# A change to a kernel

A Trainium2 kernel in Tile for eight cores. Each change is traced through the code before it is run; then its result is given, and at the end why.

## The inputs

From the reference program:

~~~python
kernel_name = 'mk_decoder_postln_d1_seqx_r4_d88e9d'
~~~

The reference program's inputs, by name, type and shape, before any split over the cores:

~~~text
x: bfloat16 [4, 512, 256]
ctx_1024: bfloat16 [4, 64, 256]
L0_attn_wq: bfloat16 [256, 256]
L0_attn_wk: bfloat16 [256, 256]
L0_attn_wv: bfloat16 [256, 256]
L0_attn_wo: bfloat16 [256, 256]
L0_xattn_wq: bfloat16 [256, 256]
L0_xattn_bq: bfloat16 [256]
L0_xattn_wk: bfloat16 [256, 256]
L0_xattn_bk: bfloat16 [256]
L0_xattn_wv: bfloat16 [256, 256]
L0_xattn_bv: bfloat16 [256]
L0_xattn_wo: bfloat16 [256, 256]
L0_xattn_bo: bfloat16 [256]
L0_ffn_router_w: bfloat16 [256, 8]
L0_ffn_router_b: bfloat16 [8]
L0_ffn_w1: bfloat16 [8, 256, 256]
L0_ffn_b1: bfloat16 [8, 256]
L0_ffn_w2: bfloat16 [8, 256, 256]
L0_ffn_b2: bfloat16 [8, 256]
~~~

## The kernel

This version passes the check below. Parts that the changes do not touch are left out, as marked.

~~~python
import ml_dtypes
import numpy as np
import concourse.bass as bass
import concourse.tile as tile
from concourse import mybir
F32 = mybir.dt.float32
BF16 = mybir.dt.bfloat16
ALU = mybir.AluOpType
AF = mybir.ActivationFunctionType
AX = mybir.AxisListType
PSUM = bass.MemoryType.PSUM
NEG = -30000.0
PICKED = -1.0e30
def input_shard_spec():
    return {
        "x": (("core_a", "core_b"), None, None),
        "ctx_1024": (("core_a", "core_b"), None, None),
        "L0_attn_wq": ("hbm", None),
        "L0_attn_wk": ("hbm", None),
        "L0_attn_wv": ("hbm", None),
    }
C_ID, C_CT, C_M1, C_M2, C_TRI, C_IOTA, C_RA, C_MB, C_MC, C_SB, C_SC, C_TROW = (
    0, 128, 256, 384, 512, 640, 768, 774, 779, 797, 809, 817)
C_I64 = 817 + 512
C_NI64 = C_I64 + 128
C_N = C_NI64 + 128
def _constants():
    k = np.arange(128)[:, None]
    q = np.arange(128)[None, :]
    cb = np.zeros((128, C_N), np.float32)
    cb[:, C_ID:C_ID + 128] = k == q
    cb[:, C_CT:C_CT + 128] = np.where(k > q, NEG, 0.0)
    lt = (k < q).astype(np.float32)
    cb[:, C_M1:C_M1 + 128] = np.where(k == q, -1024.0, 1.0 - lt)
    cb[:, C_M2:C_M2 + 128] = np.where(k == q, -2048.0, 2 * lt)
    cb[:, C_TRI:C_TRI + 128] = lt
    cb[:, C_IOTA:C_IOTA + 128] = q + 1
    cb[:, C_RA:C_RA + 6] = [1, -1, 0, 2, 1, 0]
    for j in range(4):
        r = 32 * j + 16
        cb[r, C_MB] = 4
        cb[r + 1, C_MB] = 512
        cb[r + 2, C_MB + 1 + j] = 4
        for g in range(2):
            cb[r, C_MC + 9 * g] = 4
            cb[r + 1, C_MC + 9 * g] = 512
            cb[r + 2, C_MC + 9 * g + 1 + 4 * g + j] = 4
    cb[:12, C_SB:C_SB + 12] = lt[:12, :12]
    cb[:8, C_SC:C_SC + 8] = lt[:8, :8]
    cb[:, C_TROW:C_TROW + 512] = np.repeat(np.arange(4), 128)
    cb[:, C_NI64:C_NI64 + 128] = np.where(k == q, -64.0, 0.0)
    cb[:, C_I64:C_I64 + 128] = np.where(k == q, 64.0, 0.0)
    cf = np.zeros((128, 512 + 128 + 16), np.float32)
    cf[:, :512] = np.arange(512)
    cf[:, 512:640] = np.eye(128)
    cf[:, 640:656] = np.repeat(np.arange(4) * 128, 4)
    qp = np.zeros((128, 4, 8, 32), np.float32)
    qp[:, :, :, 16] = np.arange(128)[:, None, None]
    qp[:, :, :, 17] = np.arange(4)[None, :, None]
    qp[:, :, :, 18] = 1
    return cb.astype(ml_dtypes.bfloat16), cf, qp.astype(ml_dtypes.bfloat16).reshape(128, 1024)
def kernel(tc, ins, outs):
    nc = tc.nc
# ... lines 64 to 67 left out
    with (
        tc.tile_pool(name="const", bufs=1) as cpool,
        tc.tile_pool(name="wts", bufs=1) as wpool,
        tc.tile_pool(name="acts", bufs=1) as apool,
        tc.tile_pool(name="work", bufs=2) as work,
        tc.tile_pool(name="ab", bufs=2, space=PSUM) as psab,
        tc.tile_pool(name="ps", bufs=2, space=PSUM) as ps,
        tc.tile_pool(name="pst", bufs=1, space=PSUM) as pst,
        tc.tile_pool(name="pso", bufs=1, space=PSUM) as pso,
    ):
        cbn, cfn, qpn = _constants()
        cb = cpool.tile([128, C_N], BF16, name="cb")
        cf = cpool.tile([128, 656], F32, name="cf")
        q_pad = apool.tile([128, 4, 8, 32], BF16, name="q_pad")
        ident = cb[:, C_ID:C_ID + 128]
        identf = cf[:, 512:640]
        ones = cpool.tile([128, 512], BF16, name="ones")
        nc.vector.memset(ones[:], 1.0)
        nhalf = cpool.tile([128, 2], F32, name="nhalf")
        nc.vector.memset(nhalf[:], -0.5)
        gm = cpool.tile([128, 8], F32, name="gm")
        nc.gpsimd.memset(gm[:], 1.0)
        nc.gpsimd.affine_select(gm[:], gm[:], pattern=[[-16, 8]], compare_op=ALU.is_ge, fill=0.0, base=0, channel_multiplier=1)
        nc.gpsimd.affine_select(gm[:], gm[:], pattern=[[16, 8]], compare_op=ALU.is_ge, fill=0.0, base=15, channel_multiplier=-1)
        oh8 = cpool.tile([8, 8, 128], BF16, name="oh8")
        nc.gpsimd.memset(oh8[:], 0.0)
        nc.gpsimd.affine_select(oh8[:], oh8[:], pattern=[[-1, 8], [0, 128]], compare_op=ALU.not_equal, fill=1.0, base=0, channel_multiplier=1)
        oh16 = cpool.tile([16, 16, 64], BF16, name="oh16")
        nc.gpsimd.memset(oh16[:], 0.0)
        nc.gpsimd.affine_select(oh16[:], oh16[:], pattern=[[-1, 16], [0, 64]], compare_op=ALU.not_equal, fill=1.0, base=0, channel_multiplier=1)
        isz = cpool.tile([128, 1], F32, name="isz")
        x_bf = apool.tile([128, 4, 256], BF16, name="x_bf")
# ... lines 100 to 102 left out
        w3 = wpool.tile([128, 3, 256], BF16, name="w3")
        for i, n in enumerate(("wq", "wk", "wv")):
            (nc.scalar, nc.sync, nc.scalar)[i].dma_start(w3[:, i, :], ins["L0_attn_" + n][:, :])
        nc.gpsimd.dma_start(q_pad[:].rearrange("p t h d -> p (t h d)"), nc.inline_tensor(qpn, name="const_qp")[:, :])
        nc.scalar.dma_start(cb[:, 128:], cbd[:, 128:])
        nc.gpsimd.dma_start(cf[:], nc.inline_tensor(cfn, name="const_f")[:, :])
        x_own = apool.tile([128, 2, 256], BF16, name="x_own")
        nc.sync.dma_start(x_own[:], ins["x"][0, bass.ds(half * 256, 256), :].rearrange("(t p) c -> p t c", p=128))
        wo = wpool.tile([128, 2, 256], BF16, name="wo")
        nc.sync.dma_start(wo[:], ins["L0_attn_wo"][:].rearrange("(t p) c -> p t c", p=128))
        xw = {}
        for n in ("wq", "wk", "wv", "wo"):
            xw[n] = wpool.tile([128, 2, 256], BF16, name="x" + n)
            nc.sync.dma_start(xw[n][:], ins["L0_xattn_" + n].rearrange("(t p) c -> p t c", p=128))
        ctx_bf = apool.tile([64, 256], BF16, name="ctx_bf")
        nc.sync.dma_start(ctx_bf[:], ins["ctx_1024"][0])
        bq = wpool.tile([128, 2], BF16, name="bq")
        bk = wpool.tile([128, 2], BF16, name="bk")
        nc.gpsimd.dma_start(bq[:], ins["L0_xattn_bq"][:].rearrange("(t p) -> p t", p=128))
        nc.gpsimd.dma_start(bk[:], ins["L0_xattn_bk"][:].rearrange("(t p) -> p t", p=128))
        bv = wpool.tile([1, 256], BF16, name="bv")
        bo = wpool.tile([1, 256], BF16, name="bo")
        nc.gpsimd.dma_start(bv[:], ins["L0_xattn_bv"][:].unsqueeze(0))
        nc.gpsimd.dma_start(bo[:], ins["L0_xattn_bo"][:].unsqueeze(0))
        rw = wpool.tile([128, 2, 8], BF16, name="rw")
        nc.gpsimd.dma_start(rw[:], ins["L0_ffn_router_w"][:].rearrange("(t p) e -> p t e", p=128))
        rb = wpool.tile([1, 8], BF16, name="rb")
        nc.gpsimd.dma_start(rb[:], ins["L0_ffn_router_b"][:].unsqueeze(0))
        b1 = wpool.tile([128, 8, 2], BF16, name="b1")
        nc.gpsimd.dma_start(b1[:], ins["L0_ffn_b1"][:].rearrange("e (t p) -> p e t", p=128))
        b2 = wpool.tile([8, 256], BF16, name="b2")
        nc.gpsimd.dma_start(b2[:], ins["L0_ffn_b2"][:, :])
        w1 = wpool.tile([128, 8, 2, 256], BF16, name="w1")
        w2 = wpool.tile([128, 8, 2, 256], BF16, name="w2")
        def transpose_to(dst, srcs, p=128):
            pt = pst.tile([128, len(srcs), 128], BF16, name="pt", tag="pt")
            for i, s in enumerate(srcs):
                nc.tensor.transpose(pt[:, i, :p], s, ident[:p, :p])
            nc.any.tensor_copy(dst, pt[:, :, :p])
        xT = apool.tile([128, 2, 512], BF16, name="xT")
        w3T = wpool.tile([128, 2, 3, 128], BF16, name="w3T")
        with tc.high_priority():
            ptx = psab.tile([128, 2, 4, 128], BF16, name="ptx", tag="ab")
            ptw = psab.tile([128, 2, 3, 128], BF16, name="ptw", tag="ab")
# ... lines 147 to 156 left out
        k_pad = apool.tile([128, 4, 8, 32], BF16, name="k_pad")
        v_aug = apool.tile([128, 4, 8, 17], BF16, name="v_aug")
        qTm = apool.tile([128, 8, 512], BF16, name="qTm", tag="bigB")
        kT = apool.tile([128, 2, 512], BF16, name="kT")
# ... lines 161 to 164 left out
        sA_all = apool.tile([128, 8, 1024], BF16, name="sA_all")
        sE_all = apool.tile([128, 8, 512], BF16, name="sE_all")
# ... lines 167 to 172 left out
        sC = [apool.tile([128, 2, 256], BF16, name=f"sC{i}") for i in range(4)]
        misc = pso.tile([128, 512], F32, name="misc")
        def keep_warm(n, after):
            for _ in range(n):
                nc.tensor.matmul(misc[:], ident, after, start=True, stop=True)
        y_all = apool.tile([128, 4, 24, 16], BF16, name="y_all")
        a_all = apool.tile([128, 4, 24, 16], F32, name="a_all", tag="bigD")
        with tc.high_priority():
            pqs = []
            for u in range(2):
                pq = psab.tile([128, 2, 512], F32, name="pq", tag="ab")
# ... lines 184 to 192 left out
        top_all = apool.tile([128, 4, 24, 8], F32, name="top_all")
        def top2(ts, lo, n):
            for t in ts:
                for f in range(lo, lo + n):
                    nc.vector.max(top_all[:, t, f, :], a_all[:, t, f, :])
        def wT(src, name):
            dst = wpool.tile([128, 2, 256], BF16, name=name)
            pt = pst.tile([128, 2, 2, 128], BF16, name="pt", tag="pt")
            for c in range(2):
                for t in range(2):
                    nc.tensor.transpose(pt[:, c, t, :], src[:, t, c * 128:(c + 1) * 128], ident)
            nc.any.tensor_copy(dst[:].rearrange("p c (t k) -> p c t k", t=2), pt[:])
            return dst
        xwT = {n: wT(xw[n], "xT" + n) for n in ("wq", "wk", "wv", "wo")}
        ctxT = apool.tile([128, 2, 64], BF16, name="ctxT")
        transpose_to(ctxT[:], [ctx_bf[:, c * 128:(c + 1) * 128] for c in range(2)], p=64)
        bqf = wpool.tile([128, 2], F32, name="bqf")
        bkf = wpool.tile([128, 2], F32, name="bkf")
        nc.vector.tensor_copy(bqf[:], bq[:])
        nc.vector.tensor_scalar(bkf[:], bk[:], 0.25, None, ALU.mult)
        kbd = apool.tile([128, 2, 8, 64], BF16, name="kbd")
        for d in range(2):
            pk = ps.tile([128, 512], F32, name="pk", tag="ps")
            for c in range(2):
                nc.tensor.matmul(pk[:, :64], xwT["wk"][:, c, d * 128:(d + 1) * 128], ctxT[:, c, :], start=(c == 0), stop=(c == 1))
            k2 = work.tile([128, 64], F32, name="k2")
            nc.scalar.activation(k2[:], pk[:, :64], AF.Identity, bias=bkf[:, d:d + 1], scale=0.25)
            nc.gpsimd.tensor_tensor(kbd[:, d], k2[:].unsqueeze(1).to_broadcast([128, 8, 64]), gm[:].unsqueeze(2).to_broadcast([128, 8, 64]), ALU.mult)
        vbd = apool.tile([128, 8, 2, 17], BF16, name="vbd")
# ... lines 222 to 224 left out
        pv = ps.tile([128, 512], F32, name="pv", tag="ps")
# ... lines 226 to 234 left out
        rwf = wpool.tile([128, 2, 8], F32, name="rwf")
        rbf = wpool.tile([1, 8], F32, name="rbf")
        b1f = wpool.tile([128, 8, 2], F32, name="b1f")
# ... lines 238 to 240 left out
        rank_row = nc.inline_tensor(np.array([[1.0] * 8] + [[0.0] * 8] * 7, dtype="float32"), name="is_rank0")
        flag = apool.tile([8, 1], F32, name="flag")
        nc.sync.dma_start(flag[:], rank_row[bass.ds(pid, 1), :].rearrange("a p -> p a"))
        qs = apool.tile([128, 4, 8], F32, name="qs")
        with tc.high_priority():
            for u in range(2):
                t0 = 2 * u
                top2((t0, t0 + 1), 0, 16)
                keep = work.tile([128, 2, 16, 16], BF16, name="keep")
# ... lines 250 to 252 left out
        def transposed_qk(g):
            ptk = (psab if g == 0 else pst).tile([128, 4, 128], BF16, name="ptk", tag="ab" if g == 0 else "pt")
# ... lines 255 to 258 left out
            ptq = (ps if g == 0 else pst).tile([128, 4, 128], BF16, name="ptq", tag="ps" if g == 0 else "pt")
# ... lines 260 to 272 left out
        late = work.tile([128, 1], F32, name="late")
# ... lines 274 to 277 left out
        keepv = work.tile([128, 4, 8, 16], BF16, name="keepv")
        nc.vector.tensor_tensor(keepv[:], a_all[:, :, 16:24], top_all[:, :, 16:24, 1:2].to_broadcast([128, 4, 8, 16]), ALU.is_ge)
        nc.vector.tensor_tensor(v_aug[:, :, :, 0:16], y_all[:, :, 16:24], keepv[:], ALU.mult)
        km = apool.tile([128, 8], F32, name="km")
        nc.vector.tensor_tensor(qs[:], top_all[:, :, 0:8, 0], top_all[:, :, 0:8, 1], ALU.add)
        nc.vector.tensor_reduce(km[:], top_all[:, :, 8:16, 0].rearrange("p t h -> p h t"), AX.X, ALU.max)
        pk8 = ps.tile([128, 512], F32, name="pk8", tag="ps")
        nc.tensor.transpose(pk8[:8, :128], km[:], identf)
        kmx = apool.tile([8, 1], F32, name="kmx")
        nc.vector.tensor_reduce(kmx[:], pk8[:8, :128], AX.X, ALU.max)
        kdiag = apool.tile([8, 8], F32, name="kdiag")
        nc.vector.tensor_scalar(kdiag[:], identf[:8, :8], kmx[:], None, ALU.mult)
        onef = cpool.tile([128, 128], F32, name="onef")
        nc.vector.memset(onef[:], 1.0)
        pkb = ps.tile([128, 512], F32, name="pkb", tag="ps")
        nc.tensor.matmul(pkb[:, :8], onef[0:8, :], kdiag[:], start=True, stop=True)
        bound = apool.tile([128, 4, 8], F32, name="bound")
        nc.vector.tensor_tensor(bound[:], qs[:], pkb[:, :8].unsqueeze(1).to_broadcast([128, 4, 8]), ALU.mult)
        ones128 = ones[:, 0:128]
        eps = cpool.tile([128, 2], F32, name="eps")
        nc.gpsimd.memset(eps[:, 0:1], -1e-30)
        nc.gpsimd.memset(eps[:, 1:2], 1e-30)
        mone = cpool.tile([128, 4], F32, name="mone")
        nc.gpsimd.memset(mone[:], -1.0)
        m64 = cpool.tile([128, 1], F32, name="m64")
        nc.gpsimd.memset(m64[:], -64.0)
        i64 = cb[:, C_I64:C_I64 + 128]
        ni64 = cb[:, C_NI64:C_NI64 + 128]
        causal_t = cb[:, C_CT:C_CT + 128]
        o_own = apool.tile([128, 4, 128], BF16, name="o_own")
        cnt = [misc[:, 32 * g:32 * g + 32].rearrange("p (t h x) -> p t h x", t=4, h=4) for g in range(2)]
        pos = [misc[:, 64 + 68 * i:132 + 68 * i].rearrange("p (t d) -> p t d", t=4) for i in range(4)]
        hard = apool.tile([128, 2, 4, 4], BF16, name="hard")
        state = {}
        def scores(pr, masked):
            pc = ps.tile([128, 2, 256], F32, name="pc", tag="ps")
            for i in range(2):
                h = 2 * pr + i
                g = h // 4
                pa = psab.tile([128, 1024], F32, name="pa", tag="ab")
                for c, dst in ((0, pa[:, 0:512]), (1, pa[:, 512:896]), (3, pa[:, 896:1024]), (2, pc[:, i, :])):
                    nc.tensor.matmul(dst, kT[:, g, c * 128:(c + 1) * 128], qTm[:, h, c * 128:512], start=(c < 2 or (c == 2 and i == 0)), stop=False, skip_group_check=True)
                    nc.tensor.matmul(dst[:, 0:128], ident, causal_t, start=False, stop=True, skip_group_check=True)
                if masked:
                    nc.tensor.matmul(pa[:, 512:1024], i64, sA[h][:, 512:1024], start=False, stop=True, skip_group_check=True)
                    nc.tensor.matmul(pa[:, 0:512], ni64, sR[h][:], start=False, stop=True, skip_group_check=True)
                yield i, h, pa
            if masked:
                nc.tensor.matmul(pc[:].rearrange("p a b -> p (a b)"), i64, sC[pr][:].rearrange("p a b -> p (a b)"), start=False, stop=True, skip_group_check=True)
            yield 2, None, pc
        sR = {}
        def rank(pr):
            for i in range(2):
                h = 2 * pr + i
                rk = ps.tile([128, 512], F32, name="rk", tag="ps")
                nc.tensor.matmul(rk[:], cb[:, C_M1:C_M1 + 128], sA[h][:, 0:512], start=True, stop=False)
                nc.tensor.matmul(rk[:], cb[:, C_M2:C_M2 + 128], sE[h], start=False, stop=False)
                nc.tensor.matmul(rk[:, 128:512], ones128, sA[h][:, 512:896], start=False, stop=False)
                nc.tensor.matmul(rk[:, 384:512], ones128, sA[h][:, 896:1024], start=False, stop=False)
                nc.tensor.matmul(rk[:, 256:512], ones128, sC[pr][:, i, :], start=False, stop=False)
                nc.tensor.matmul(rk[:], ones128, cb[:, C_TROW:C_TROW + 512], start=False, stop=True)
                sR[h] = work.tile([128, 512], BF16, name="sR", bufs=4)
                nc.scalar.activation(sR[h][:], rk[:], AF.Sign)
        def signs(pr):
            for i, h, p in scores(pr, False):
                if i < 2:
                    nc.scalar.activation(sA[h][:, 64:1024], p[:, 64:1024], AF.Sign, bias=eps[:, 0:1])
                    nc.vector.tensor_scalar(sE[h][:, 64:512], p[:, 64:512], 0.0, 0.5, ALU.is_ge, ALU.subtract)
                else:
                    nc.scalar.activation(sC[pr][:], p[:], AF.Sign, bias=eps[:, 0:1])
        def exps(pr):
            eC = work.tile([128, 2, 256], BF16, name="eC")
            eA = []
            for i, h, p in scores(pr, True):
                if i < 2:
                    e = work.tile([128, 1024], BF16, name="eA", bufs=4)
                    nc.scalar.activation(e[:], p[:], AF.Exp, bias=m64[:])
                    eA.append(e)
                else:
                    nc.scalar.activation(eC[:], p[:], AF.Exp, bias=m64[:])
            state[pr] = (eA, eC)
        def chunk(a, c_, i, c, t):
            if c == 0:
                return a[:, 128 * t:128 * t + 128]
            if c == 1:
                return a[:, 512 + 128 * (t - 1):512 + 128 * t]
            if c == 3:
                return a[:, 896:1024]
            return c_[:, i, 128 * (t - 2):128 * (t - 1)]
        def count(pr):
            for i in range(2):
                h = 2 * pr + i
                g, j = h // 4, h % 4
                for t in range(4):
                    dst = cnt[g][:, t, j, :]
                    nc.tensor.matmul(dst, sA[h][:, 128 * t:128 * t + 128], cb[:, C_RA:C_RA + 2], start=True, stop=False)
                    nc.tensor.matmul(dst, sE[h][:, 128 * t:128 * t + 128], cb[:, C_RA + 2:C_RA + 4], start=False, stop=(t == 0))
                    for c in range(1, t + 1):
                        nc.tensor.matmul(dst, chunk(sA[h], sC[pr], i, c, t), cb[:, C_RA + 4:C_RA + 6], start=False, stop=(c == t))
        def finish(pr):
            eA, eC = state.pop(pr)
            for i in range(2):
# ... lines 380 to 382 left out
                for t in range(4):
                    for c in range(t + 1):
                        nc.tensor.matmul(po[:, t, :], chunk(pA, eC, i, c, t), v_aug[:, c, h, :], start=(c == 0), stop=(c == t))
                pos_ = work.tile([128, 4, 17], F32, name="pos_")
                nc.scalar.activation(pos_[:], po, AF.Copy)
                rd = work.tile([128, 4], F32, name="rd")
                nc.gpsimd.tensor_tensor(rd[:], pos_[:, :, 16], mone[:], ALU.pow)
                nc.gpsimd.tensor_tensor(o_own[:, :, 16 * h:16 * h + 16], pos_[:, :, 0:16], rd[:].unsqueeze(2).to_broadcast([128, 4, 16]), ALU.mult)
        def flags(g):
            ct = work.tile([128, 4, 4], F32, name="ct")
            fl = work.tile([128, 4, 4], F32, name="fl")
            f2 = work.tile([128, 4, 4], F32, name="f2")
            bd = cf[:, 640:656].rearrange("p (t h) -> p t h", t=4)
            nc.vector.tensor_tensor(ct[:], cnt[g][:, :, :, 0], bd, ALU.add)
            nc.vector.tensor_tensor(fl[:], cnt[g][:, :, :, 1], ct[:], ALU.add)
            nc.vector.tensor_scalar(fl[:], fl[:], 0.0, None, ALU.is_lt)
            nc.vector.scalar_tensor_tensor(fl[:], ct[:], 0.0, fl[:], ALU.is_gt, ALU.max)
            nc.vector.tensor_scalar(f2[:], bound[:, :, 4 * g:4 * g + 4], 312.0, None, ALU.is_gt)
            nc.vector.tensor_tensor(hard[:, g], fl[:], f2[:], ALU.max)
        def search(name, H, n, heads, kcols, tri_c, groups, pst, tg, pst2, tg2):
            nk = kcols // 128
            pp = pst.tile([128, 512], F32, name="pp", tag=tg)
            nc.tensor.matmul(pp[:n, 0:1], H, ones[:, 0:1], start=True, stop=True)
            tot = work.tile([n, 128], BF16, name="tot" + name)
            nc.vector.tensor_copy(tot[:], pp[:n, 0:1].to_broadcast([n, 128]))
            pp2 = pst.tile([128, 512], F32, name="pp2", tag=tg)
            nc.tensor.matmul(pp2[:, :n], cb[:, C_TRI:C_TRI + 128], H, start=True, stop=False)
            nc.tensor.matmul(pp2[:, :n], tot[:], cb[:n, tri_c:tri_c + n], start=False, stop=True)
            slot = work.tile([128, n], BF16, name="slot" + name)
            nc.vector.scalar_tensor_tensor(slot[:], pp2[:, :n], 1.0, H, ALU.add, ALU.mult)
            G = work.tile([128, n, 128], BF16, name="G" + name, bufs=1)
            nc.vector.tensor_tensor(G[:], cb[:, C_IOTA:C_IOTA + 128].unsqueeze(1).to_broadcast([128, n, 128]), slot[:].unsqueeze(2).to_broadcast([128, n, 128]), ALU.is_equal)
            yield
            ng = len(groups)
            ph = pst.tile([128, 2, 128], F32, name="phq", tag=tg)
            for gi, g in enumerate(groups):
                for j in range(4):
                    cols = [(i, t) for i, (t, h) in enumerate(heads) if h == 4 * g + j]
                    for a, (i, t) in enumerate(cols):
                        nc.tensor.matmul(ph[32 * j:32 * j + 32, gi, :], q_pad[:, t, 4 * g + j, :], G[:, i, :], start=(a == 0), stop=(a == len(cols) - 1))
            qh = work.tile([128, 2, 128], BF16, name="qh" + name)
            nc.scalar.activation(qh[:, :ng], ph[:, :ng], AF.Copy, scale=0.25)
            nh = 4 * ng
            mc = C_MB if ng == 1 else C_MC
            pm_ = pst.tile([128, 512], F32, name="pmeta", tag=tg)
            for gi in range(ng):
                nc.tensor.matmul(pm_[:, :1 + nh], qh[:, gi, :], cb[:, mc + 9 * gi:mc + 9 * gi + 1 + nh], start=(gi == 0), stop=(gi == ng - 1))
            meta = work.tile([128, 9], F32, name="meta" + name)
            nc.vector.tensor_copy(meta[:, :1 + nh], pm_[:, :1 + nh])
            qb = work.tile([128, 1], F32, name="qb" + name)
            nc.vector.tensor_scalar(qb[:], meta[:, 0:1], 1e25, 5e24, ALU.mult, ALU.add)
            ramp = work.tile([128, kcols], F32, name="ramp" + name, bufs=1)
            nc.scalar.activation(ramp[:, :kcols], cf[:, :kcols], AF.Identity, bias=qb[:], scale=-1e25)
            psh = pst.tile([128, 512], F32, name="psh", tag=tg)
            for gi, g in enumerate(groups):
                nc.tensor.matmul(psh[:, :kcols], qh[:, gi, :], kT[:, g, :kcols], start=(gi == 0), stop=(gi == ng - 1))
            s = work.tile([128, kcols], F32, name="s" + name, bufs=1)
            nc.vector.tensor_tensor(s[:, :kcols], psh[:, :kcols], ramp[:, :kcols], ALU.min)
            yield
            buf = work.tile([128, kcols], F32, name="buf" + name, bufs=1)
            top = work.tile([128, 8, 8], F32, name="top" + name)
            for r in range(8):
                src = s if r == 0 else buf
                nc.vector.max(top[:, r, :], src[:, :kcols])
                nc.vector.match_replace(buf[:, :kcols], top[:, r, :], src[:, :kcols], PICKED)
                if r == 0:
                    nm = work.tile([128, 1], F32, name="nm" + name)
                    nc.vector.tensor_scalar(nm[:], top[:, 0, 0:1], -1.0, None, ALU.mult)
                    p = work.tile([128, kcols], BF16, name="p" + name, bufs=1)
                    nc.scalar.activation(p[:, :kcols], s[:, :kcols], AF.Exp, bias=nm[:])
                if r % 2 == 1:
                    yield
            den = work.tile([128, 1], F32, name="den" + name)
            pm = work.tile([128, kcols], BF16, name="pm" + name, bufs=1)
            nc.vector.scalar_tensor_tensor(pm[:, :kcols], buf[:, :kcols], PICKED * 0.5, p[:, :kcols], ALU.is_lt, ALU.mult, accum_out=den[:])
            pt = pst2.tile([128, 4, 128], BF16, name="pt", tag=tg2)
            for c in range(nk):
                nc.tensor.transpose(pt[:, c, :], pm[:, c * 128:(c + 1) * 128], ident)
            pmT = work.tile([128, 4, 128], BF16, name="pmT" + name, bufs=1)
            nc.scalar.activation(pmT[:, :nk], pt[:, :nk], AF.Copy)
            hs = work.tile([128, 8], F32, name="hs" + name)
            nc.vector.reciprocal(den[:], den[:])
            nc.vector.tensor_scalar(hs[:, :nh], meta[:, 1:1 + nh], den[:], None, ALU.mult)
            pv = pst2.tile([128, 8, 16], F32, name="pvh", tag=tg2)
            h0 = 4 * groups[0]
            for c in range(nk):
                nc.tensor.matmul(pv[:, :nh, :], pmT[:, c, :], v_aug[:, c, h0:h0 + nh, 0:16], start=(c == 0), stop=(c == nk - 1))
            oh_ = work.tile([128, 8, 16], BF16, name="oh" + name)
            nc.vector.tensor_tensor(oh_[:, :nh, :], pv[:, :nh, :], hs[:, :nh].unsqueeze(2).to_broadcast([128, nh, 16]), ALU.mult)
            sc = work.tile([128, kcols], BF16, name="sc" + name, bufs=1)
            nc.gpsimd.tensor_scalar(sc[:, :kcols], cf[:, :kcols], meta[:, 0:1], None, ALU.is_equal)
            pad = pst2.tile([128, 4, 8, 16], F32, name="pad", tag=tg2)
            for t in sorted({t for t, _ in heads}):
                nc.tensor.matmul(pad[:, t, :nh, :], sc[:, 128 * t:128 * t + 128], oh_[:, :nh, :], start=True, stop=True)
            hm_ = hard[:].bitcast(mybir.dt.uint16)
            for g in groups:
                for t in sorted({t for t, _ in heads}):
                    gi = 4 * (g - groups[0])
                    nc.vector.copy_predicated(
                        o_own[:, t, 64 * g:64 * g + 64].rearrange("p (h d) -> p h d", h=4),
                        hm_[:, g, t, :].unsqueeze(2).to_broadcast([128, 4, 16]),
                        pad[:, t, gi:gi + 4, :])
            yield
        def step(*its):
            for it in its:
                next(it, None)
        hB = [[(t, 4 * g + j) for t in (1, 2, 3) for j in range(4)] for g in range(2)]
        hC = [(0, h) for h in range(8)]
        nc.vector.tensor_copy(w1[:, 0, 0, 0:1], kT[:, 0, 0:1])
        nc.vector.tensor_copy(w2[:, 0, 0, 0:1], kT[:, 0, 0:1])
        nc.sync.dma_start(w1[:], ins["L0_ffn_w1"][:].rearrange("e (t p) h -> p e t h", p=128))
        nc.sync.dma_start(w2[:], ins["L0_ffn_w2"][:].rearrange("e (t p) h -> p e t h", p=128))
        signs(0)
        transposed_qk(1)
        signs(1)
        count(0)
        count(1)
        flags(0)
        sB0 = search("B0", hard[:, 0, 1:4, :].rearrange("p t h -> p (t h)"), 12, hB[0], 512, C_SB, (0,), pst, "pt", pst, "pt")
        step(sB0)
        signs(2)
        step(sB0)
        signs(3)
        count(2)
        count(3)
        flags(1)
        sB1 = search("B1", hard[:, 1, 1:4, :].rearrange("p t h -> p (t h)"), 12, hB[1], 512, C_SB, (1,), pst, "pt", ps, "ps")
        hardC = apool.tile([128, 8], BF16, name="hardC")
        nc.vector.tensor_copy(hardC[:].rearrange("p (g h) -> p g h", g=2), hard[:, :, 0, :])
        sC_ = search("Cx", hardC[:], 8, hC, 128, C_SC, (0, 1), pst, "pt", pst, "pt")
        step(sB1)
        step(sB1)
# ... lines 515 to 517 left out
        for pr in range(4):
# ... lines 519 to 521 left out
            finish(pr)
        for it in (sB0, sC_, sB1):
            for _ in range(8):
                step(it)
        oT_own = apool.tile([128, 512], BF16, name="oT_own")
        transpose_to(oT_own[:].rearrange("p (t k) -> p t k", t=4), [o_own[:, t, :] for t in range(4)])
        oT_all = apool.tile([128, 8, 512], BF16, name="oT_all", tag="bigB")
        with tc.collective(replica_groups=[list(range(8))], shared_outs=[oT_all[:]], sems=1) as cc:
            inc = cc.remote_dma_broadcast_einops(oT_all[:], oT_own[:], remote_sem=cc.sems[0], repeat="R p f -> S p R f")
            cc.wait_inc(cc.sems[0], inc, acquire=[oT_all[:]])
        oT = apool.tile([128, 2, 256], BF16, name="oT")
# ... lines 533 to 536 left out
        def layernorm(y, dst, dst2=None):
            st = work.tile([128, 6], F32, name="st")
            mv = work.tile([128, 2], F32, name="mv")
            nc.vector.bn_stats(st[:], y)
            nc.vector.bn_aggr(mv[:], st[:])
            rs = work.tile([128, 1], F32, name="rs")
            nc.vector.tensor_scalar(rs[:], mv[:, 1:2], 1e-5, None, ALU.add)
            nc.gpsimd.tensor_tensor(rs[:], rs[:], nhalf[:, 0:1], ALU.pow)
            nc.vector.tensor_scalar(dst, y, mv[:, 0:1], rs[:], ALU.subtract, ALU.mult)
            if dst2 is not None:
                nc.vector.tensor_scalar(dst2, y, mv[:, 0:1], rs[:], ALU.subtract, ALU.mult)
        x1 = apool.tile([128, 2, 256], F32, name="x1")
        x1b = apool.tile([128, 2, 256], BF16, name="x1b")
        keep_warm(9, oT_own[:])
        for t in range(2):
            pa = ps.tile([128, 512], F32, name="pa1", tag="ps")
            for c in range(2):
                nc.tensor.matmul(pa[:, :256], oT[:, c, t * 128:(t + 1) * 128], woT[:, c, :], start=(c == 0), stop=(c == 1))
            y1 = work.tile([128, 256], F32, name="y1")
# ... lines 556 to 558 left out
        x1T = apool.tile([128, 2, 256], BF16, name="x1T")
        pt1 = pst.tile([128, 2, 2, 128], BF16, name="pt1", tag="pt")
# ... lines 561 to 565 left out
        q2T = apool.tile([128, 2, 256], BF16, name="q2T")
        for d in range(2):
            pq2 = ps.tile([128, 512], F32, name="pq2", tag="ps")
# ... lines 569 to 574 left out
        m2T = apool.tile([16, 256], BF16, name="m2T")
        ptm = pst.tile([128, 2, 128], BF16, name="ptm", tag="pt")
        for t in range(2):
            psr = psab.tile([128, 2, 512], F32, name="psr", tag="ab")
            for d in range(2):
                nc.tensor.matmul(psr[:, d, :], q2T[:, d, t * 128:(t + 1) * 128], kbd[:, d].rearrange("p a b -> p (a b)"), start=True, stop=True)
            mx = work.tile([128, 16], F32, name="mx")
            for d in range(2):
                nc.vector.tensor_reduce(mx[:, 8 * d:8 * d + 8], psr[:, d, :].rearrange("p (a b) -> p a b", a=8), AX.X, ALU.max)
            mb = work.tile([128, 16], BF16, name="mb")
# ... lines 585 to 588 left out
        p2 = apool.tile([128, 8, 256], BF16, name="p2", tag="bigC")
        for pr2 in range(4):
            psc = (psab if pr2 % 2 == 0 else ps).tile([128, 2, 256], F32, name="psc", tag=("ab", "ps")[pr2 % 2])
# ... lines 592 to 597 left out
        o2 = apool.tile([128, 2, 256], BF16, name="o2")
        po2s = [pool_.tile([128, 16, 17], F32, name="po2", tag=tag_) for pool_, tag_ in ((psab, "ab"), (ps, "ps"))]
# ... lines 600 to 602 left out
        o2T = apool.tile([128, 2, 256], BF16, name="o2T")
        pt2 = pst.tile([128, 2, 2, 128], BF16, name="pt2", tag="pt")
        keep_warm(3, p2[:, 6:8].rearrange("p a b -> p (a b)"))
        for t in range(2):
            rd2 = work.tile([128, 16], F32, name="rd2")
# ... lines 608 to 613 left out
        x2 = apool.tile([128, 2, 256], F32, name="x2")
        for t in range(2):
            pa = ps.tile([128, 512], F32, name="pa2", tag="ps")
# ... lines 617 to 619 left out
            y1 = work.tile([128, 256], F32, name="y1")
# ... lines 621 to 623 left out
        x2Tf = apool.tile([128, 2, 256], F32, name="x2Tf")
        x2T = apool.tile([128, 2, 256], BF16, name="x2T")
        ptf = psab.tile([128, 2, 256], F32, name="ptf", tag="ab")
# ... lines 627 to 633 left out
        pl = ps.tile([128, 2, 8], F32, name="pl", tag="ps")
        t8 = apool.tile([128, 2, 8], F32, name="t8")
# ... lines 636 to 641 left out
        df = apool.tile([128, 2], F32, name="df")
        nc.vector.tensor_tensor(df[:], t8[:, :, 1], t8[:, :, 0], ALU.subtract)
        e2 = apool.tile([128, 2], F32, name="e2")
        nc.scalar.activation(e2[:], df[:], AF.Exp)
        gl = apool.tile([128, 2], F32, name="gl")
        nc.scalar.activation(gl[:], e2[:], AF.Gelu)
        g12 = apool.tile([128, 2, 2], F32, name="g12")
        oh = apool.tile([128, 2, 2, 8], F32, name="oh")
# ... lines 650 to 655 left out
        wm = apool.tile([128, 2, 8], F32, name="wm")
        nc.vector.tensor_tensor(wm[:], oh[:, 0], oh[:, 1], ALU.add)
        wmb = apool.tile([128, 2, 8], BF16, name="wmb")
        nc.vector.tensor_scalar(wmb[:], wm[:], 320.0, None, ALU.min)
        sums_p = ps.tile([8, 2], F32, name="sums_p", tag="ps")
# ... lines 661 to 663 left out
        sums = apool.tile([8, 2], F32, name="sums")
        nc.vector.tensor_copy(sums[:], sums_p[:])
        wmT = [apool.tile([8, 256], BF16, name=f"wmT{i}") for i in range(2)]
        def mask_rows(i):
            ptw_ = pst.tile([128, 2, 128], BF16, name="ptw_", tag="pt")
            for t in range(2):
                nc.tensor.transpose(ptw_[:8, t, :], wmb[:, t, :], ident)
            nc.vector.tensor_copy(wmT[i][:].rearrange("p (t k) -> p t k", t=2), ptw_[:8])
        mask_rows(0)
        all_sums = apool.tile([8, 8, 2], F32, name="all_sums")
# ... lines 674 to 676 left out
        pf = [ps.tile([128, 512], F32, name=f"pf{t}", tag="ps") for t in range(2)]
        hms, wbs = {}, {}
        def mask_bc(e):
            pb = pst.tile([128, 2, 256], F32, name="pb", tag="pt")
            for i in range(2):
                nc.tensor.matmul(pb[:, i, :], oh8[:, e + i, :], wmT[1 if e == 0 else 0][:], start=True, stop=True)
            wbs[e] = work.tile([128, 2, 256], BF16, name="wb", bufs=4)
            (nc.scalar.copy if e == 2 else nc.vector.tensor_copy)(wbs[e][:], pb[:])
        def expert_in(e):
            xin = work.tile([128, 2, 2, 256], BF16, name="xin", tag="eA", bufs=4)
            for i in range(2):
                nc.vector.tensor_tensor(xin[:, i], x2T[:], wbs[e][:, i, :].unsqueeze(1).to_broadcast([128, 2, 256]), ALU.mult)
            ph = psab.tile([128, 2, 2, 256], F32, name="ph", tag="ab")
            hh = work.tile([128, 2, 2, 256], BF16, name="hh")
            hms[e] = work.tile([128, 2, 2, 256], BF16, name="hmt", tag="eA", bufs=4)
# ... lines 692 to 698 left out
        def expert_out(e):
            for t in range(2):
                tk = slice(t * 128, (t + 1) * 128)
                for i in range(2):
                    for hc in range(2):
                        nc.tensor.matmul(pf[t][:, :256], hms[e][:, i, hc, tk], w2[:, e + i, hc, :], start=(e == 2 and i == 0 and hc == 0), stop=(e == 0 and i == 1 and hc == 1))
# ... lines 705 to 710 left out
        tot = apool.tile([8, 2], F32, name="tot")
# ... lines 712 to 724 left out
        fin = [apool.tile([128, 256], BF16, name=f"fin{t}") for t in range(2)]
        every = [apool.tile([128, 8, 256], BF16, name=f"every{t}", tag=("bigC", "bigD")[t]) for t in range(2)]
        for t in range(2):
            y1 = work.tile([128, 256], F32, name="y1")
# ... lines 729 to 740 left out
~~~

## The check

Each version is built for the chip and then run in the instruction-level simulator with its race detector on. The run must end, and the outputs must be finite and agree with the reference within bounds. A version can fail by a data race, a semaphore race, a deadlock, NaN or inf, wrong values, a read of memory that it has not written, or a refusal by the build. The simulator fills memory that was never written with NaN and refuses most reads of bytes that still belong to an earlier tile. Tile gives a tile its slot at its first write; tiles of one tag take their slots in the order in which the code first writes them, while other ready work may be reordered; a deadlock over slots is found when the kernel is built. The race detector takes semaphore waits and drains, with what follows from them, as order. Queue order serves between TensorE's matmuls and transposes, except in the row-tile case below; on another engine it does not order a compute instruction's write after an earlier compute instruction's read, whatever the distance. It also counts as data races, when nothing orders them, two engines on one PSUM bank and 32-partition quadrant, reads included; two matmuls from different row tiles of one tiling mode into one bank and quadrant; and two Pool instructions in which different Q7 cores both read or both write the same 16 partitions, the cores being counted from each operand's start partition. A wait on an engine's compute instruction covers its earlier compute instructions. Most reads of SBUF or PSUM bytes last written under another tensor's name are refused, padding included.

## Change 1, to the kernel above

~~~diff
--- before.py
+++ after.py
@@ -10,7 +10,11 @@
 AX = mybir.AxisListType
 PSUM = bass.MemoryType.PSUM
 NEG = -30000.0
-PICKED = -1.0e30
+PICKED = -1.0e37
+BIG = 1.0e30
+DROP_B = 40
+DROP_C = 32
+SLOTS = 128
 def input_shard_spec():
     return {
         "x": (("core_a", "core_b"), None, None),
@@ -20,8 +24,8 @@
         "L0_attn_wv": ("hbm", None),
     }
 C_ID, C_CT, C_M1, C_M2, C_TRI, C_IOTA, C_RA, C_MB, C_MC, C_SB, C_SC, C_TROW = (
-    0, 128, 256, 384, 512, 640, 768, 774, 779, 797, 809, 817)
-C_I64 = 817 + 512
+    0, 128, 256, 384, 512, 640, 768, 774, 780, 798, 810, 818)
+C_I64 = 818 + 512
 C_NI64 = C_I64 + 128
 C_N = C_NI64 + 128
 def _constants():
@@ -38,22 +42,24 @@
     cb[:, C_RA:C_RA + 6] = [1, -1, 0, 2, 1, 0]
     for j in range(4):
         r = 32 * j + 16
-        cb[r, C_MB] = 4
-        cb[r + 1, C_MB] = 512
-        cb[r + 2, C_MB + 1 + j] = 4
+        cb[r, C_MB] = -4
+        cb[r + 1, C_MB] = -512
+        cb[r + 2, C_MB + 1 + j] = -4
+        cb[r + 3, C_MB + 5] = -2
         for g in range(2):
-            cb[r, C_MC + 9 * g] = 4
-            cb[r + 1, C_MC + 9 * g] = 512
-            cb[r + 2, C_MC + 9 * g + 1 + 4 * g + j] = 4
+            cb[r, C_MC + 9 * g] = -4
+            cb[r + 1, C_MC + 9 * g] = -512
+            cb[r + 2, C_MC + 9 * g + 1 + 4 * g + j] = -4
     cb[:12, C_SB:C_SB + 12] = lt[:12, :12]
     cb[:8, C_SC:C_SC + 8] = lt[:8, :8]
     cb[:, C_TROW:C_TROW + 512] = np.repeat(np.arange(4), 128)
     cb[:, C_NI64:C_NI64 + 128] = np.where(k == q, -64.0, 0.0)
     cb[:, C_I64:C_I64 + 128] = np.where(k == q, 64.0, 0.0)
-    cf = np.zeros((128, 512 + 128 + 16), np.float32)
+    cf = np.zeros((128, 512 + 128 + 16 + 512), np.float32)
     cf[:, :512] = np.arange(512)
     cf[:, 512:640] = np.eye(128)
     cf[:, 640:656] = np.repeat(np.arange(4) * 128, 4)
+    cf[:, 656:] = 511 - np.arange(512)
     qp = np.zeros((128, 4, 8, 32), np.float32)
     qp[:, :, :, 16] = np.arange(128)[:, None, None]
     qp[:, :, :, 17] = np.arange(4)[None, :, None]
@@ -77,7 +83,7 @@
     ):
         cbn, cfn, qpn = _constants()
         cb = cpool.tile([128, C_N], BF16, name="cb")
-        cf = cpool.tile([128, 656], F32, name="cf")
+        cf = cpool.tile([128, 1168], F32, name="cf")
         q_pad = apool.tile([128, 4, 8, 32], BF16, name="q_pad")
         ident = cb[:, C_ID:C_ID + 128]
         identf = cf[:, 512:640]
@@ -95,7 +101,9 @@
         oh16 = cpool.tile([16, 16, 64], BF16, name="oh16")
         nc.gpsimd.memset(oh16[:], 0.0)
         nc.gpsimd.affine_select(oh16[:], oh16[:], pattern=[[-1, 16], [0, 64]], compare_op=ALU.not_equal, fill=1.0, base=0, channel_multiplier=1)
-        isz = cpool.tile([128, 1], F32, name="isz")
+        lr = cpool.tile([128, 1], F32, name="lr")
+        nc.gpsimd.memset(lr[:], 1.0)
+        nc.gpsimd.affine_select(lr[:], lr[:], pattern=[[0, 1]], compare_op=ALU.is_ge, fill=0.0, base=-64 - DROP_C, channel_multiplier=1)
         x_bf = apool.tile([128, 4, 256], BF16, name="x_bf")
         cbd = nc.inline_tensor(cbn, name="const_bf")
         nc.scalar.dma_start(cb[:, :128], cbd[:, :128])
@@ -307,7 +315,8 @@
         o_own = apool.tile([128, 4, 128], BF16, name="o_own")
         cnt = [misc[:, 32 * g:32 * g + 32].rearrange("p (t h x) -> p t h x", t=4, h=4) for g in range(2)]
         pos = [misc[:, 64 + 68 * i:132 + 68 * i].rearrange("p (t d) -> p t d", t=4) for i in range(4)]
-        hard = apool.tile([128, 2, 4, 4], BF16, name="hard")
+        hb = apool.tile([128, 2, 2, 4, 4], BF16, name="hb")
+        hard, bad = hb[:, 0], hb[:, 1]
         state = {}
         def scores(pr, masked):
             pc = ps.tile([128, 2, 256], F32, name="pc", tag="ps")
@@ -391,14 +400,20 @@
         def flags(g):
             ct = work.tile([128, 4, 4], F32, name="ct")
             fl = work.tile([128, 4, 4], F32, name="fl")
-            f2 = work.tile([128, 4, 4], F32, name="f2")
             bd = cf[:, 640:656].rearrange("p (t h) -> p t h", t=4)
             nc.vector.tensor_tensor(ct[:], cnt[g][:, :, :, 0], bd, ALU.add)
             nc.vector.tensor_tensor(fl[:], cnt[g][:, :, :, 1], ct[:], ALU.add)
+            nc.vector.tensor_scalar(hard[:, g, 1:4], ct[:, 1:4], 0.0, None, ALU.is_gt)
             nc.vector.tensor_scalar(fl[:], fl[:], 0.0, None, ALU.is_lt)
-            nc.vector.scalar_tensor_tensor(fl[:], ct[:], 0.0, fl[:], ALU.is_gt, ALU.max)
-            nc.vector.tensor_scalar(f2[:], bound[:, :, 4 * g:4 * g + 4], 312.0, None, ALU.is_gt)
-            nc.vector.tensor_tensor(hard[:, g], fl[:], f2[:], ALU.max)
+            nc.vector.scalar_tensor_tensor(hard[:, g, 0], ct[:, 0], 0.0, fl[:, 0], ALU.is_gt, ALU.max)
+            nc.gpsimd.tensor_copy(q_pad[:, 1:4, 4 * g:4 * g + 4, 19], ct[:, 1:4])
+            tb = work.tile([128, 4, 4], F32, name="tb")
+            nc.gpsimd.tensor_scalar(tb[:], bound[:, :, 4 * g:4 * g + 4], 312.0, None, ALU.is_gt)
+            t2 = work.tile([128, 4, 4], F32, name="t2")
+            nc.gpsimd.tensor_scalar(t2[:, 1:4], ct[:, 1:4], 2.0 * DROP_B, None, ALU.is_gt)
+            nc.gpsimd.tensor_tensor(t2[:, 1:4], t2[:, 1:4], fl[:, 1:4], ALU.add)
+            nc.gpsimd.tensor_scalar(t2[:, 0], hard[:, g, 0], lr[:], None, ALU.mult)
+            nc.gpsimd.tensor_tensor(bad[:, g], tb[:], t2[:], ALU.add)
         def search(name, H, n, heads, kcols, tri_c, groups, pst, tg, pst2, tg2):
             nk = kcols // 128
             pp = pst.tile([128, 512], F32, name="pp", tag=tg)
@@ -421,40 +436,54 @@
                     for a, (i, t) in enumerate(cols):
                         nc.tensor.matmul(ph[32 * j:32 * j + 32, gi, :], q_pad[:, t, 4 * g + j, :], G[:, i, :], start=(a == 0), stop=(a == len(cols) - 1))
             qh = work.tile([128, 2, 128], BF16, name="qh" + name)
-            nc.scalar.activation(qh[:, :ng], ph[:, :ng], AF.Copy, scale=0.25)
+            nc.scalar.activation(qh[:, :ng], ph[:, :ng], AF.Copy, scale=-0.25)
             nh = 4 * ng
+            nm_ = nh + 3 - ng
             mc = C_MB if ng == 1 else C_MC
             pm_ = pst.tile([128, 512], F32, name="pmeta", tag=tg)
             for gi in range(ng):
-                nc.tensor.matmul(pm_[:, :1 + nh], qh[:, gi, :], cb[:, mc + 9 * gi:mc + 9 * gi + 1 + nh], start=(gi == 0), stop=(gi == ng - 1))
+                nc.tensor.matmul(pm_[:, :nm_], qh[:, gi, :], cb[:, mc + 9 * gi:mc + 9 * gi + nm_], start=(gi == 0), stop=(gi == ng - 1))
             meta = work.tile([128, 9], F32, name="meta" + name)
-            nc.vector.tensor_copy(meta[:, :1 + nh], pm_[:, :1 + nh])
-            qb = work.tile([128, 1], F32, name="qb" + name)
-            nc.vector.tensor_scalar(qb[:], meta[:, 0:1], 1e25, 5e24, ALU.mult, ALU.add)
-            ramp = work.tile([128, kcols], F32, name="ramp" + name, bufs=1)
-            nc.scalar.activation(ramp[:, :kcols], cf[:, :kcols], AF.Identity, bias=qb[:], scale=-1e25)
+            nc.vector.tensor_copy(meta[:, :nm_], pm_[:, :nm_])
+            rev = cf[:, 656 + 512 - kcols:656 + 512]
             psh = pst.tile([128, 512], F32, name="psh", tag=tg)
             for gi, g in enumerate(groups):
-                nc.tensor.matmul(psh[:, :kcols], qh[:, gi, :], kT[:, g, :kcols], start=(gi == 0), stop=(gi == ng - 1))
+                nc.tensor.matmul(psh[:, :kcols], qh[:, gi, :], kT[:, g, :kcols][:, ::-1], start=(gi == 0), stop=(gi == ng - 1))
             s = work.tile([128, kcols], F32, name="s" + name, bufs=1)
-            nc.vector.tensor_tensor(s[:, :kcols], psh[:, :kcols], ramp[:, :kcols], ALU.min)
+            p = work.tile([128, kcols], BF16, name="p" + name, bufs=1)
+            msk = work.tile([128, 40], F32, name="msk" + name)
+            if ng == 1:
+                rounds = DROP_B // 8
+                mm = work.tile([128, kcols], F32, name="mm" + name, bufs=1)
+                nc.gpsimd.tensor_scalar(mm[:], rev, meta[:, 0:1], -2.0, ALU.is_gt, ALU.mult)
+                sg = work.tile([128, kcols], F32, name="sg" + name, bufs=1)
+                nc.scalar.activation(sg[:], psh[:, :kcols], AF.Sign, bias=eps[:, 0:1], scale=-1.0)
+                nc.gpsimd.tensor_tensor(sg[:], sg[:], mm[:], ALU.add)
+                nc.vector.tensor_scalar(msk[:, :DROP_B], cf[:, :DROP_B], meta[:, nm_ - 1:nm_], -3e38, ALU.is_ge, ALU.mult)
+                nc.scalar.activation(p[:], psh[:, :kcols], AF.Exp, scale=-1.0)
+                nc.vector.scalar_tensor_tensor(s[:], sg[:], BIG, psh[:, :kcols], ALU.mult, ALU.min)
+            else:
+                rounds = DROP_C // 8
+                qb = work.tile([128, 1], F32, name="qb" + name)
+                nc.vector.tensor_scalar(qb[:], meta[:, 0:1], 1e28, 5e27, ALU.mult, ALU.add)
+                ramp = work.tile([128, kcols], F32, name="ramp" + name, bufs=1)
+                nc.scalar.activation(ramp[:], rev, AF.Identity, bias=qb[:], scale=-1e28)
+                nc.vector.tensor_scalar(msk[:, :DROP_C], cf[:, 63:63 + DROP_C], meta[:, 0:1], -3e38, ALU.is_ge, ALU.mult)
+                nc.scalar.activation(p[:], psh[:, :kcols], AF.Exp, scale=-1.0)
+                nc.vector.tensor_tensor(s[:], psh[:, :kcols], ramp[:], ALU.min)
             yield
             buf = work.tile([128, kcols], F32, name="buf" + name, bufs=1)
-            top = work.tile([128, 8, 8], F32, name="top" + name)
-            for r in range(8):
+            top = work.tile([128, 5, 8], F32, name="top" + name)
+            for r in range(rounds):
                 src = s if r == 0 else buf
-                nc.vector.max(top[:, r, :], src[:, :kcols])
-                nc.vector.match_replace(buf[:, :kcols], top[:, r, :], src[:, :kcols], PICKED)
-                if r == 0:
-                    nm = work.tile([128, 1], F32, name="nm" + name)
-                    nc.vector.tensor_scalar(nm[:], top[:, 0, 0:1], -1.0, None, ALU.mult)
-                    p = work.tile([128, kcols], BF16, name="p" + name, bufs=1)
-                    nc.scalar.activation(p[:, :kcols], s[:, :kcols], AF.Exp, bias=nm[:])
-                if r % 2 == 1:
-                    yield
+                nc.vector.max(top[:, r, :], src[:])
+                nc.vector.tensor_tensor(top[:, r, :], top[:, r, :], msk[:, 8 * r:8 * r + 8], ALU.add)
+                nc.vector.match_replace(buf[:], top[:, r, :], src[:], PICKED)
+            yield
             den = work.tile([128, 1], F32, name="den" + name)
             pm = work.tile([128, kcols], BF16, name="pm" + name, bufs=1)
-            nc.vector.scalar_tensor_tensor(pm[:, :kcols], buf[:, :kcols], PICKED * 0.5, p[:, :kcols], ALU.is_lt, ALU.mult, accum_out=den[:])
+            nc.vector.scalar_tensor_tensor(pm[:][:, ::-1], buf[:], -1e24, p[:], ALU.is_gt, ALU.mult, accum_out=den[:])
+            nc.vector.tensor_scalar(den[:], den[:], 1e-37, None, ALU.max)
             pt = pst2.tile([128, 4, 128], BF16, name="pt", tag=tg2)
             for c in range(nk):
                 nc.tensor.transpose(pt[:, c, :], pm[:, c * 128:(c + 1) * 128], ident)
@@ -474,7 +503,7 @@
             pad = pst2.tile([128, 4, 8, 16], F32, name="pad", tag=tg2)
             for t in sorted({t for t, _ in heads}):
                 nc.tensor.matmul(pad[:, t, :nh, :], sc[:, 128 * t:128 * t + 128], oh_[:, :nh, :], start=True, stop=True)
-            hm_ = hard[:].bitcast(mybir.dt.uint16)
+            hm_ = hb[:].bitcast(mybir.dt.uint16)[:, 0]
             for g in groups:
                 for t in sorted({t for t, _ in heads}):
                     gi = 4 * (g - groups[0])
@@ -523,6 +552,54 @@
         for it in (sB0, sC_, sB1):
             for _ in range(8):
                 step(it)
+        pfb = pst.tile([128, 512], F32, name="pfb", tag="pt")
+        nc.tensor.matmul(pfb[0:1, 0:64], ones[:, 0:1], hb[:].rearrange("p a g t h -> p (a g t h)"), start=True, stop=True)
+        acc = apool.tile([1, 4], F32, name="acc")
+        fb = pfb[0:1, 0:64].rearrange("p (a g t h) -> p a g t h", a=2, g=2, t=4)
+        dmy = work.tile([1, 32], F32, name="dmy")
+        d12 = dmy[:, 0:12].rearrange("p (t h) -> p t h", t=3)
+        nc.scalar.activation(d12, fb[:, 0, 0, 1:4], AF.Copy, accum_out=acc[:, 0:1])
+        nc.scalar.activation(d12, fb[:, 0, 1, 1:4], AF.Copy, accum_out=acc[:, 1:2])
+        nc.scalar.activation(dmy[:, 0:8].rearrange("p (g h) -> p g h", g=2), fb[:, 0, :, 0], AF.Copy, accum_out=acc[:, 2:3])
+        nc.scalar.activation(dmy[:], pfb[0:1, 32:64], AF.Copy, scale=1000.0, accum_out=acc[:, 3:4])
+        nc.gpsimd.tensor_scalar(acc[:], acc[:], SLOTS + 0.5, None, ALU.is_gt)
+        nc.gpsimd.tensor_tensor(acc[:, 0:2], acc[:, 0:2], acc[:, 2:4], ALU.add)
+        need = apool.tile([1, 1], mybir.dt.int32, name="need")
+        nc.gpsimd.tensor_tensor(acc[:, 2:3], acc[:, 0:1], acc[:, 1:2], ALU.add)
+        nc.gpsimd.tensor_copy(need[:], acc[:, 2:3])
+        too_many = nc.values_load(need[0:1, 0:1], min_val=0, max_val=4, skip_runtime_bounds_check_because="a count, compared only")
+        with tc.If(too_many > 0):
+            for t in range(4):
+                n, nk = 128 * (t + 1), t + 1
+                for h in range(8):
+                    psd = psab.tile([128, 512], F32, name="psd", tag="ab")
+                    nc.tensor.matmul(psd[:, :n], qTm[:, h, 128 * t:128 * t + 128], kT[:, h // 4, :n], start=True, stop=True)
+                    sd = work.tile([128, 512], F32, name="sB0", bufs=1)
+                    nc.vector.tensor_copy(sd[:, :n], psd[:, :n])
+                    nc.gpsimd.affine_select(sd[:, :n], sd[:, :n], pattern=[[-1, n]], compare_op=ALU.is_ge, fill=-BIG, base=128 * t, channel_multiplier=1)
+                    bd_ = work.tile([128, 512], F32, name="bufB0", bufs=1)
+                    td = work.tile([128, 8, 8], F32, name="td")
+                    for r in range(8):
+                        src = sd if r == 0 else bd_
+                        nc.vector.max(td[:, r, :], src[:, :n])
+                        nc.vector.match_replace(bd_[:, :n], td[:, r, :], src[:, :n], PICKED)
+                    nm = work.tile([128, 1], F32, name="nm")
+                    nc.vector.tensor_scalar(nm[:], td[:, 0, 0:1], -1.0, None, ALU.mult)
+                    pd = work.tile([128, 512], BF16, name="pB0", bufs=1)
+                    nc.scalar.activation(pd[:, :n], sd[:, :n], AF.Exp, bias=nm[:])
+                    den = work.tile([128, 1], F32, name="dend")
+                    pmd = work.tile([128, 512], BF16, name="pmB0", bufs=1)
+                    nc.vector.scalar_tensor_tensor(pmd[:, :n], bd_[:, :n], PICKED * 0.5, pd[:, :n], ALU.is_lt, ALU.mult, accum_out=den[:])
+                    nc.vector.reciprocal(den[:], den[:])
+                    ptd = pst.tile([128, 4, 128], BF16, name="ptd", tag="pt")
+                    for c in range(nk):
+                        nc.tensor.transpose(ptd[:, c, :], pmd[:, c * 128:(c + 1) * 128], ident)
+                    pmT = work.tile([128, 4, 128], BF16, name="pmTB0", bufs=1)
+                    nc.scalar.activation(pmT[:, :nk], ptd[:, :nk], AF.Copy)
+                    pvd = ps.tile([128, 512], F32, name="pvd", tag="ps")
+                    for c in range(nk):
+                        nc.tensor.matmul(pvd[:, 0:16], pmT[:, c, :], v_aug[:, c, h, 0:16], start=(c == 0), stop=(c == nk - 1))
+                    nc.vector.tensor_scalar(o_own[:, t, 16 * h:16 * h + 16], pvd[:, 0:16], den[:], None, ALU.mult)
         oT_own = apool.tile([128, 512], BF16, name="oT_own")
         transpose_to(oT_own[:].rearrange("p (t k) -> p t k", t=4), [o_own[:, t, :] for t in range(4)])
         oT_all = apool.tile([128, 8, 512], BF16, name="oT_all", tag="bigB")
~~~

### Trace

1. The hunks in order.
 - Constants: `PICKED` becomes -1e37; `BIG`, `DROP_B`, `DROP_C`, `SLOTS` are new.
 - `cb` offsets from `C_MC` move by one; metadata columns change sign and gain one; `cf` grows to 1168 columns.
 - `isz` goes; `lr` arrives, written by Pool.
 - `hard` becomes a view of `hb`, beside `bad`.
 - `flags` writes `hard`, `q_pad` column 19 and `bad`.
 - `search` uses negated, reversed scores and drops the smallest positives; it has fewer yields.
 - `hm_` is taken from `hb`.
 - After the searches: a count in `pfb` (tag "pt"), `acc`, `need`, and a `tc.If` with a dense fallback on tags "ab", "pt", "ps" and several work tags.

2. Offsets. `C_MB` 774 now needs six columns (0 to 5), ending at 780 = `C_MC`. Two groups of nine end at 798 = `C_SB`; +12 is 810, +8 is 818, +512 is `C_I64`. For one group `nm_` = 4+3-1 = 6; for two it is 8+3-2 = 9. `meta` has nine columns, so both fit.

3. Metadata signs. `scale=-0.25` times -4 gives position p; -0.25 times -512 gives 128t; row r+2 gives 1. Row r+3 gives -0.25·ct·-2 = ct/2. The sign flips cancel.

4. What is ct/2? `cnt` column 0 sums ±1 over t+1 chunks: 2P - 128(t+1), and `bd` adds 128t. So ct = 2(P-64), and ct/2 is the number of positive scores beyond 64. In bf16, even integers up to 256 are exact, and ct above 80 sets `bad`.

5. Does `q_pad` column 19 spoil the scores? It joins columns 16 to 18, which already hold nonzero numbers in the `qh` that multiplies `kT`; the old product is right only where the key padding is zero. The lines that fill `k_pad` are left out. `transposed_qk(1)` comes before `flags(1)` in code, so its reads of `q_pad` precede the Pool write, and Tile tracks that dependency. In `search`, the `ph` matmul follows the write.

6. Search B, values. Column i holds key 511-i with -score. `sg` is +1 for a positive score, else -1, and future keys get -2 more. `s = min(sg*1e30, -score)` leaves -score only for valid positives; all others are at or below -1e30. With ct/2 = 3, `msk` is zero at indices 0 to 2 and -3e38 at 3 to 39. Round 0 takes the eight largest; entries 3 to 7 become about -3e38, match nothing and replace nothing. Rounds 1 to 4 are fully masked. `buf > -1e24` then keeps P-3 = 64 keys. At ct/2 = 40, five rounds drop exactly 40. -1e30 plus -3e38 stays finite.

7. Empty slots in B. Zero queries give psh = 0, sign -1 and nothing kept, so den is 0. The new floor 1e-37 gives reciprocal 1e37; `hs` = 0 times that is 0. No NaN arises here.

8. Search C. `rev` starts at 656+384 and runs 127 to 0. The ramp is 1e28·(pos+0.5-rev): at least 5e27 for valid keys, at most -5e27 for future ones. `cf[:, 63:95]` is 63 to 94; for pos = 64 one entry is active, for pos = 95 thirty-two are. Rows from 96 up have `lr` = 1 (base -96) and set `bad` where hard. The limit fits.

9. Exponent without a maximum: `exp(score)` with bound at most 312·0.25 = 78 is near 7e33, inside fp32 and bf16. Larger bounds go to the fallback.

10. Engines and memory. All Pool operands added are in SBUF; PSUM is read by ScalarE and VectorE only, and each VectorE instruction has at most one PSUM tensor. `psh` is read by ScalarE (Sign, Exp) and VectorE: one bank, two engines. These are accesses of one Tile tensor, and Tile serialises same-bank pairs, which closes the collision the Trainium skill's PSUM page warns of. The added Pool operands start at partition 0, so among them the same cores touch the same partitions.

11. Reversed views: `kT[...][:, ::-1]` as moving operand and `pm[:][:, ::-1]` as output. The steps are -1 within one row. The Trainium skill's VectorE page names step ±1 as a condition of its faster modes. It does not give a rule for a moving operand with a negative step; nothing printed forbids it.

12. Who writes `hb` before `pfb` reads all 64 columns? Each `flags(g)` writes `hard[:, g, 1:4]`, `hard[:, g, 0]` and the whole of `bad[:, g]`, with `t2` filled in both parts. Both g run, so every byte is written. `acc` gets its four columns from four `accum_out`s before Pool reads it. `need` is written before `values_load`.

13. Yields. The old `search` had seven, the new has four: G, s, rounds, end. Could a step run the last part, with `copy_predicated` into `o_own`, before `finish` overwrites it? Printed steps before the loop: two for `sB0`, two for `sB1`; both stop after `s`. The eight steps per search after the loop exhaust each. Lines 515 to 517 and 519 to 521 are left out and must at least issue ranks and exps; a fourth step there would reorder that write. The printed lines do not show one, so the question stays as residual risk.

14. Slots. At each yield the last "pt" tile (`pp2`, `psh` or `pad`) has all its readers already issued, so the "pt" slot is not held across generators. The fallback's `sB0`, `bufB0`, `pB0`, `pmB0`, `pmTB0` share search tags with equal shapes, and `sB0` is exhausted before. `psd`, `ptd` and `pvd` are consumed within an iteration. `qTm` is read inside the If before `oT_all` takes tag "bigB"; the order of writes agrees.

15. Fallback values. t = 0 uses n = 128, t = 3 uses n = 512. `affine_select` keeps 128t+p-k ≥ 0; eight rounds pick 64. In short rows the picked -1e30 entries have exp 0. `pmd` is read only up to nk·128 = n. `o_own` is overwritten for all t, h. Counts above 128.5 or any `bad` make `need` positive.

16. Space: `cf` adds 2 KiB; `mm` and `sg` add 8 KiB against 4 KiB of removed `ramp`; the rest is small. The full total cannot be formed from the printed lines. `isz` has no printed user.

17. Weighing. The arithmetic, the bounds and the coverage of `hb` all close. The riskiest new access is the earlier `copy_predicated` into `o_own`; the eight-step loop after `finish` is the printed line that places it. Left over are hidden steps and the negative-step operand. The forecast is a pass, with wrong values as the main alternative.

Verdict before the run: it passes the check (chance of passing: 66 in 100).

### Result

The version passed the check.

## Why change 1 passed

A near version read memory that it had not written, or went out of bounds:

~~~text
concourse.bass_interp.WorkerFailure: Worker process crashed during simulation: 1 (exit code 1), 2 (exit code 1), 3 (exit code 1), 4 (exit code 1), 5 (exit code 1), 6 (exit code 1), 7 (exit code 1), 8 (exit code 1)
Worker 1 raised RuntimeError: Attempt to read data for sbuf tensor metaCx_886 (id: 113) accessed memory that's partially uninitialized
(The other workers' errors are in this exception's `raised`, and on stderr.)
~~~

From that version to this one:

~~~diff
--- before.py
+++ after.py
@@ -439,5 +439,5 @@
             nc.scalar.activation(qh[:, :ng], ph[:, :ng], AF.Copy, scale=-0.25)
             nh = 4 * ng
-            nm_ = nh + 2 - ng
+            nm_ = nh + 3 - ng
             mc = C_MB if ng == 1 else C_MC
             pm_ = pst.tile([128, 512], F32, name="pmeta", tag=tg)
~~~

The place is the width `nm_`. For search Cx, `groups` is `(0, 1)`, so `ng` is 2, `nh` is 8 and `nm_ = nh + 3 - ng` is 9. `nc.vector.tensor_copy(meta[:, :nm_], pm_[:, :nm_])` then fills columns 0 to 8. The later `meta[:, 1:1 + nh]` reads columns 1 to 8, all written.

The near version had `nm_ = nh + 2 - ng`, which gives 8. Columns 0 to 7 are written and column 8, the indicator of the last head, is never written. The message names `metaCx_886` as "partially uninitialized"; the read is the one that forms `hs`, since every other read of `meta` in Cx is `meta[:, 0:1]`, which lies inside the written part.

For one group that version gives 5. The `hs` read of columns 1 to 4 is covered, so B meets no unwritten bytes, but `meta[:, nm_ - 1:nm_]` would be column 4, a head indicator, in place of ct/2 in column 5. What that wrong drop count would do to the outputs is not shown: B's masks come before that read of Cx in the code, but the simulation stopped at Cx before any output was compared.

The deciding rule, that the simulator refuses most reads of a tile's bytes that were not written first, comes from the message and the check; the widths come from the code.

On a chip. No chip run of this version is shown, and a pass in the simulator leaves that open.

The trace in hindsight. The forecast was right. Step 2 decided it in part: it recounts `nm_` as 6 and 9 and says "`meta` has nine columns, so both fit". That shows that the copy stays inside the tile; it does not go on to the read `meta[:, 1:1 + nh]`, which needs columns 1 to 8 written.

The result settles three doubts for the simulator: the negative step of step 11, where no rule was found, and steps 5 and 13, which rested on left-out lines for the key padding and the hidden generator steps. Step 16's space total, which could not be formed, is settled by the build.

To carry over. When one column-count formula serves two group counts, evaluate it for each and compare the columns written with the last column read later, as well as with the tile's width.
